# A change to a kernel

A Trainium2 kernel in Tile for eight cores. Each change is traced through the code before it is run; then its result is given, and at the end why.

## The inputs

From the reference program:

~~~python
kernel_name = 'mk_decoder_preln_d1_seqx_r4_b51232'
~~~

The reference program's inputs, by name, type and shape, before any split over the cores:

~~~text
x: bfloat16 [4, 512, 512]
fside_BxS2xS2_0: bfloat16 [4, 512, 512]
ctx_1024: bfloat16 [4, 512, 256]
L0_attn_w_qa: bfloat16 [512, 384]
L0_attn_q_norm_w: bfloat16 [384]
L0_attn_w_qb: bfloat16 [384, 3072]
L0_attn_w_kva: bfloat16 [512, 192]
L0_attn_kv_norm_w: bfloat16 [128]
L0_attn_w_kvb: bfloat16 [128, 4096]
L0_attn_w_o: bfloat16 [2048, 512]
L0_ffn_router_w: bfloat16 [8, 512]
L0_ffn_w1: bfloat16 [8, 512, 128]
L0_ffn_w2: bfloat16 [8, 128, 512]
L0_ffn_w3: bfloat16 [8, 512, 128]
~~~

## The kernel

This version passes the check below.

~~~python
import math
from contextlib import ExitStack
import numpy as np
from concourse import bass, mybir
from concourse.mybir import AluOpType as ALU, ActivationFunctionType as AF, AxisListType as AX
BF = mybir.dt.bfloat16
F32 = mybir.dt.float32
I32 = mybir.dt.int32
def input_shard_spec():
    return {
        "x": (("core_a", "core_b"), None, None),
        "fside_BxS2xS2_0": (("core_a", "core_b"), None, None),
        "ctx_1024": (("core_a", "core_b"), None, None),
    }
def _tables():
    dr = 64
    pos2 = np.arange(0, dr, 2, dtype=np.float32)
    inv = (1.0 / 10000.0 ** (pos2 / dr)).astype(np.float32)
    wl = 2.0 * np.pi / inv
    ramp = np.clip((2048 / wl - 1.0) / 3.0, 0.0, 1.0)
    inv = inv * (1.0 - ramp) + inv / 16.0 * ramp
    fr = np.outer(np.arange(512, dtype=np.float32), inv)
    emb = np.concatenate([fr, fr], axis=-1)
    f = 0.1 * math.log(16.0) + 1.0
    return (np.cos(emb) * f).astype(np.float32), (np.sin(emb) * f).astype(np.float32)
def kernel(tc, ins, outs):
    import ml_dtypes
    nc = tc.nc
    V, S, T, G, SY = nc.vector, nc.scalar, nc.tensor, nc.gpsimd, nc.sync
    bf = ml_dtypes.bfloat16
    SCALE = 1.0 / math.sqrt(192.0)
    MAGIC = float(1.5 * 2 ** 23)
    SAFE = 1e15
    TINY = float(2.0 ** -62)
    x, fs, ctx = ins["x"], ins["fside_BxS2xS2_0"], ins["ctx_1024"]
    out = outs[0]
    OFF = (0, 256, 448, 576)
    cos, sin = _tables()
    qt = np.zeros((2, 128, 2, 256), np.float32)
    kt = np.zeros((128, 2, 512), np.float32)
    mk = np.zeros((2, 128, 64), np.float32)
    am = np.zeros((2, 128, 2, 512), np.float32)
    for hh in range(2):
        kt[hh * 64:hh * 64 + 64, 0] = cos.T
        kt[hh * 64:hh * 64 + 64, 1] = sin.T
    for p in range(2):
        own = 2 * np.arange(256) + p
        for hh in range(2):
            qt[p, hh * 64:hh * 64 + 64, 0] = cos[own].T
            qt[p, hh * 64:hh * 64 + 64, 1] = sin[own].T
        mk[p] = (np.arange(128)[:, None] <= own[None, :64])
        for s in range(2):
            am[p, :, s] = np.where(np.arange(512)[None, :] <= own[s * 128:(s + 1) * 128, None], 0.0, -1e30)
    qt_d = nc.inline_tensor(qt, "qtab")
    kt_d = nc.inline_tensor(kt, "ktab")
    mk_d = nc.inline_tensor(mk.astype(bf), "masktab")
    am_d = nc.inline_tensor(am.astype(bf), "addmask")
    id_d = nc.inline_tensor(np.eye(128, dtype=np.float32).astype(bf), "identbf")
    idf_d = nc.inline_tensor(np.eye(128, dtype=np.float32), "identf")
    rot = np.zeros((128, 128), np.float32)
    for m in range(128):
        if m % 64 < 32:
            rot[m + 32, m] = -1
        else:
            rot[m - 32, m] = 1
    rot_d = nc.inline_tensor(rot.astype(bf), "rottab")
    pid = nc.partition_id()
    par = pid % 2
    b2 = (pid // 2) * 2
    es = ExitStack()
    with es:
        wp = es.enter_context(tc.tile_pool(name="w", bufs=1))
        sb = es.enter_context(tc.tile_pool(name="sb", bufs=1))
        ps = es.enter_context(tc.tile_pool(name="ps", bufs=4, space=bass.MemoryType.PSUM))
        ea = ExitStack()
        wk = ea.enter_context(tc.tile_pool(name="wk", bufs=2))
        sa = ea.enter_context(tc.tile_pool(name="sa", bufs=1))
        def pt(name="pt"):
            return ps.tile([128, 512], F32, tag="a", name=name)
        def ptb(name="ptb"):
            return ps.tile([128, 1024], BF, tag="a", name=name)
        def pt2(name="pt2"):
            return ps.tile([128, 1024], F32, tag="s", bufs=2, name=name)
        xt = [sa.tile([128, 512], BF, name=f"xt{j}") for j in range(4)]
        for j in range(4):
            SY.dma_start(out=xt[j][:], in_=x[0, j * 128:(j + 1) * 128])
        wkva = sa.tile([128, 4, 192], BF, name="wkva")
        S.dma_start(out=wkva[:], in_=ins["L0_attn_w_kva"].rearrange("(p k) d -> p k d", p=128))
        ident = wp.tile([128, 128], BF, name="ident")
        S.dma_start(out=ident[:], in_=id_d[:, :])
        wqa = sa.tile([128, 4, 384], BF, name="wqa")
        S.dma_start(out=wqa[:], in_=ins["L0_attn_w_qa"].rearrange("(p k) d -> p k d", p=128))
        qnw = wp.tile([128, 3], BF, name="qnw")
        G.dma_start(out=qnw[:], in_=ins["L0_attn_q_norm_w"].rearrange("(k p) -> p k", p=128))
        kvw = wp.tile([128, 1], BF, name="kvw")
        G.dma_start(out=kvw[:], in_=ins["L0_attn_kv_norm_w"].rearrange("(p k) -> p k", p=128))
        wqbv = ins["L0_attn_w_qb"].rearrange("(k p) d -> p k d", p=128)
        wq = [sa.tile([128, 3, 768], BF, name=f"wq{g}") for g in range(4)]
        ktab = sa.tile([128, 2, 512], F32, name="ktab_s")
        SY.dma_start(out=ktab[:], in_=kt_d[:, :, :])
        SY.dma_start(out=wq[0][:], in_=wqbv[:, :, 0:768])
        wkvb = wp.tile([128, 16, 256], BF, name="wkvb")
        SY.dma_start(out=wkvb[:], in_=ins["L0_attn_w_kvb"].rearrange("p (h d) -> p h d", h=16))
        rotm = sa.tile([128, 128], BF, name="rotm")
        SY.dma_start(out=rotm[:], in_=rot_d[:, :])
        qtab = sa.tile([128, 2, 256], F32, name="qtab_s")
        SY.dma_start(out=qtab[:], in_=qt_d[bass.ds(par, 1)])
        mask = sa.tile([128, 64], BF, name="mask_s")
        SY.dma_start(out=mask[:], in_=mk_d[bass.ds(par, 1)])
        for g in range(1, 4):
            SY.dma_start(out=wq[g][:], in_=wqbv[:, :, g * 768:(g + 1) * 768])
        fsn = wp.tile([128, 4, 512], BF, name="fsn")
        SY.dma_start(out=fsn[:], in_=fs[0].rearrange("(k p) d -> p k d", p=128))
        dwn = wp.tile([128, 4, 256], BF, name="dwn")
        SY.dma_start(out=dwn[:], in_=ctx[0].rearrange("(k p) d -> p k d", p=128))
        identf = wp.tile([128, 128], F32, name="identf_s")
        SY.dma_start(out=identf[:], in_=idf_d[:, :])
        wo = wp.tile([128, 16, 512], BF, name="wo")
        for g in range(2):
            SY.dma_start(out=wo[:, g * 8:g * 8 + 8], in_=ins["L0_attn_w_o"].rearrange("(h p) d -> p h d", p=128)[:, g * 8:g * 8 + 8])
        xg = x[0].rearrange("(i g) d -> g i d", g=2)
        xo = wp.tile([128, 2, 512], BF, name="xo")
        SY.dma_start(out=xo[:], in_=xg[bass.ds(par, 1)].rearrange("g (s p) d -> p (g s) d", p=128))
        rw = wp.tile([8, 512], BF, name="rw")
        SY.dma_start(out=rw[:], in_=ins["L0_ffn_router_w"][:, :])
        w1 = wp.tile([128, 8, 4, 128], BF, name="w1")
        w3 = wp.tile([128, 8, 4, 128], BF, name="w3")
        w2 = wp.tile([128, 8, 512], BF, name="w2")
        for e in (0, 4):
            SY.dma_start(out=w1[:, e:e + 4], in_=ins["L0_ffn_w1"][e:e + 4].rearrange("e (p k) f -> p e (k f)", p=128))
            SY.dma_start(out=w3[:, e:e + 4], in_=ins["L0_ffn_w3"][e:e + 4].rearrange("e (p k) f -> p e (k f)", p=128))
        SY.dma_start(out=w2[:], in_=ins["L0_ffn_w2"].rearrange("e f d -> f e d"))
        ones = wp.tile([128, 128], BF, name="ones")
        V.memset(ones[:], 1.0)
        onesf = wp.tile([128, 128], F32, name="onesf")
        G.memset(onesf[:], 1.0)
        epsln = wp.tile([128, 1], F32, name="epsln")
        V.memset(epsln[:], 1e-5)
        epsr = wp.tile([128, 1], F32, name="epsr")
        V.memset(epsr[:], 1e-6)
        tiny = wp.tile([128, 1], F32, name="tiny")
        V.memset(tiny[:], TINY)
        magic = wp.tile([128, 1], F32, name="magic")
        V.memset(magic[:], MAGIC)
        LNEXP, SILU = "natural_log_exp_and_others", "silu_and_others"
        S.preload_act_table_set(LNEXP)
        def table(name, ins):
            with tc.issue_after(ins):
                S.preload_act_table_set(name)
        qnwf = wp.tile([128, 3], F32, name="qnwf")
        G.tensor_copy(qnwf[:], qnw[:])
        kvwf = wp.tile([128, 1], F32, name="kvwf")
        G.tensor_copy(kvwf[:], kvw[:])
        def rsqrt(o, i, scale, eps, pool):
            t = pool.tile(list(i.shape), F32, tag=f"rs{i.shape[-1]}", bufs=1 if i.shape[-1] > 1 else 2, name="rs")
            S.activation(out=t[:], in_=i, func=AF.Ln, bias=eps[:, 0:1], scale=scale)
            S.activation(out=o, in_=t[:], func=AF.Exp, scale=-0.5)
        def layernorm(o, i, pool):
            st = pool.tile([128, 6], F32, name="st")
            V.bn_stats(st[:], i)
            mv = pool.tile([128, 2], F32, name="mv")
            V.bn_aggr(mv[:], st[:])
            r = pool.tile([128, 1], F32, name="rst")
            rsqrt(r[:], mv[:, 1:2], 1.0, epsln, pool)
            V.tensor_scalar(out=o, in0=i, scalar1=mv[:, 0:1], scalar2=r[:, 0:1], op0=ALU.subtract, op1=ALU.mult)
        wA = sa.tile([128, 4, 128], BF, name="wA")
        wB = sa.tile([128, 4, 128], BF, name="wB")
        for u in range(2):
            o = 64 * u
            G.tensor_copy(wA[:, :, o:o + 64], wkva[:, :, 128:192])
            G.tensor_scalar(out=wB[:, :, o:o + 32], in0=wkva[:, :, 160:192], scalar1=-1.0, scalar2=None, op0=ALU.mult)
            G.tensor_copy(wB[:, :, o + 32:o + 64], wkva[:, :, 128:160])
        xnT = sa.tile([128, 4, 512], BF, name="xnT")
        for j in range(4):
            xn = wk.tile([128, 512], BF, name="xn")
            layernorm(xn[:], xt[j][:], wk)
            xv = xn[:].rearrange("t (p k) -> t k p", k=4)
            p = ptb()
            for k in range(4):
                T.transpose(p[:, k * 128:(k + 1) * 128], xv[:, k], ident[:])
            S.activation(out=xnT[:, :, j * 128:(j + 1) * 128], in_=p[:, 0:512].rearrange("p (k c) -> p k c", k=4), func=AF.Copy)
        kvT = sa.tile([128, 512], BF, name="kvT")
        krT = sa.tile([128, 512], BF, name="krT")
        pk = pt()
        for k in range(4):
            T.matmul(pk[:], wkva[:, k, 0:128], xnT[:, k], start=(k == 0), stop=(k == 3))
        sq = wk.tile([128, 512], BF, bufs=1, name="sq")
        S.activation(out=sq[:], in_=pk[:], func=AF.Square)
        qan = sa.tile([128, 3, 256], BF, name="qan")
        xown = xnT[:].rearrange("p k (i g) -> p k g i", g=2)
        sq3 = wk.tile([128, 3, 256], BF, bufs=1, name="sq3")
        pqq = pt2("pqq")
        pq = [pqq[:, 0:256], pqq[:, 256:512], pqq[:, 512:768]]
        for r in range(3):
            for k in range(4):
                T.matmul(pq[r], wqa[:, k, r * 128:(r + 1) * 128], xown[:, k, bass.ds(par, 1), :], start=(k == 0), stop=(k == 3))
        S.activation(out=sq3[:], in_=pqq[:, 0:768].rearrange("p (r q) -> p r q", r=3), func=AF.Square)
        pss = pt()
        T.matmul(pss[:], ones[:], sq[:], start=True, stop=True)
        rk = wk.tile([128, 512], F32, bufs=1, name="rk")
        rsqrt(rk[:], pss[:], 1.0 / 128, epsr, wk)
        V.scalar_tensor_tensor(out=kvT[:], in0=pk[:], scalar=kvwf[:, 0:1], in1=rk[:], op0=ALU.mult, op1=ALU.mult)
        pss = pt()
        for r in range(3):
            T.matmul(pss[:, 0:256], ones[:], sq3[:, r], start=(r == 0), stop=(r == 2))
        rq = wk.tile([128, 256], F32, bufs=1, name="rq")
        rsqrt(rq[:], pss[:, 0:256], 1.0 / 384, epsr, wk)
        for r in range(3):
            V.scalar_tensor_tensor(out=qan[:, r], in0=pq[r], scalar=qnwf[:, r:r + 1], in1=rq[:], op0=ALU.mult, op1=ALU.mult)
        pa, pb = pt(), pt()
        for k in range(4):
            T.matmul(pa[:], wA[:, k], xnT[:, k], start=(k == 0), stop=(k == 3))
        for k in range(4):
            T.matmul(pb[:], wB[:, k], xnT[:, k], start=(k == 0), stop=(k == 3))
        ta = wk.tile([128, 512], F32, bufs=1, name="ta")
        tb = wk.tile([128, 512], F32, bufs=1, name="tb")
        V.tensor_tensor(out=ta[:], in0=pa[:], in1=ktab[:, 0], op=ALU.mult)
        V.tensor_tensor(out=tb[:], in0=pb[:], in1=ktab[:, 1], op=ALU.mult)
        G.tensor_tensor(out=krT[:], in0=ta[:], in1=tb[:], op=ALU.add)
        wukT = [sa.tile([128, 8, 128], BF, name=f"wukT{g}") for g in range(2)]
        def wuk(g):
            p = ptb()
            for h in range(8):
                T.transpose(p[:, h * 128:(h + 1) * 128], wkvb[:, g * 8 + h, 0:128], ident[:])
            V.tensor_copy(wukT[g][:], p[:].rearrange("p (h c) -> p h c", h=8))
        qc = [sa.tile([128, 4, 256], BF, name=f"qc{g}") for g in range(4)]
        qr = [sa.tile([128, 2, 256], BF, name=f"qr{g}") for g in range(4)]
        P = [sa.tile([128, 2, 2, 640], BF, name=f"P{g}") for g in range(4)]
        att = [sa.tile([128, 4, 256], BF, name=f"att{g}") for g in range(4)]
        wqr = [sa.tile([128, 3, 4, 64], BF, name=f"wqr{g}") for g in range(4)]
        chk = sa.tile([128, 20], F32, name="chk")
        vn = sa.tile([128, 4, 128], BF, name="vn")
        def Q(g):
            wv = wq[g][:].rearrange("p k (h d) -> p k h d", d=192)
            G.tensor_copy(wqr[g][:], wv[:, :, :, 128:192])
            pr = pt()
            for u in range(2):
                for r in range(3):
                    T.matmul(pr[:, u * 256:(u + 1) * 256], wqr[g][:, r, 2 * u:2 * u + 2].rearrange("p h d -> p (h d)"), qan[:, r], start=(r == 0), stop=(r == 2))
            qraw = wk.tile([128, 2, 256], BF, name="qraw")
            prv = pr[:].rearrange("p (u q) -> p u q", u=2)
            S.activation(out=qraw[:], in_=prv, func=AF.Copy)
            t1 = wk.tile([128, 2, 256], BF, name="rt1")
            V.tensor_tensor(out=t1[:], in0=prv, in1=qtab[:, None, 0].to_broadcast([128, 2, 256]), op=ALU.mult)
            qn = []
            for v in range(2):
                pn = pt()
                for u in range(2):
                    for r in range(3):
                        T.matmul(pn[:, u * 256:(u + 1) * 256], wv[:, r, 2 * v + u, 0:128], qan[:, r], start=(r == 0), stop=(r == 2))
                qn.append(wk.tile([128, 512], BF, name="qn"))
                S.activation(out=qn[v][:], in_=pn[:], func=AF.Copy)
            p2 = pt()
            T.matmul(p2[:], rotm[:], qraw[:].rearrange("p u q -> p (u q)"), start=True, stop=True)
            t2 = wk.tile([128, 2, 256], BF, name="rt2")
            V.tensor_tensor(out=t2[:], in0=p2[:].rearrange("p (u q) -> p u q", u=2), in1=qtab[:, None, 1].to_broadcast([128, 2, 256]), op=ALU.mult)
            V.tensor_tensor(out=qr[g][:], in0=t1[:], in1=t2[:], op=ALU.add)
            for v in range(2):
                pc = pt()
                for u in range(2):
                    T.matmul(pc[:, u * 256:(u + 1) * 256], wukT[g // 2][:, 4 * (g % 2) + 2 * v + u], qn[v][:, u * 256:(u + 1) * 256], start=True, stop=True)
                V.tensor_copy(qc[g][:, 2 * v:2 * v + 2], pc[:].rearrange("p (u q) -> p u q", u=2))
        def SC(g):
            qcv = qc[g][:].rearrange("p (v u) q -> p u v q", u=2)
            for i, kbs in enumerate(((0,), (1,), (2, 3))):
                w = sum(256 - 64 * kb for kb in kbs)
                pp = pt2()
                pv = pp[:].rearrange("p (u z) -> p u z", u=2)[:, :, 0:2 * w].rearrange("p u (v q) -> p u v q", v=2)
                c = {}
                o = 0
                for kb in kbs:
                    n = 256 - 64 * kb
                    c[kb] = pv[:, :, :, o:o + n]
                    o += n
                for kb in kbs:
                    for u in range(2):
                        T.matmul(c[kb][:, u], kvT[:, kb * 128:(kb + 1) * 128], qcv[:, u, :, 64 * kb:256], start=(kb == kbs[0]), stop=False, skip_group_check=True)
                for kb in kbs:
                    for u in range(2):
                        T.matmul(c[kb][:, u], krT[64 * u:64 * u + 64, kb * 128:(kb + 1) * 128], qr[g][64 * u:64 * u + 64, :, 64 * kb:256], start=False, stop=True, skip_group_check=True)
                S.activation(out=P[g][:, :, :, OFF[kbs[0]]:OFF[kbs[0]] + w], in_=pv, func=AF.Exp, scale=SCALE, accum_out=chk[:, g * 3 + i:g * 3 + i + 1])
                for kb in kbs:
                    m = P[g][:].rearrange("p u v q -> p (u v) q")[:, :, OFF[kb]:OFF[kb] + 64]
                    G.tensor_tensor(out=m, in0=m, in1=mask[:, None, :].to_broadcast([128, 4, 64]), op=ALU.mult)
        def PV(g):
            Pf = P[g][:].rearrange("p u v q -> p (u v) q")
            ac = wk.tile([128, 2, 2, 192], BF, name="ac")
            af = ac[:].rearrange("p u v q -> p (u v) q")
            V.tensor_tensor(out=af, in0=Pf[:, :, 64:256], in1=Pf[:, :, 256:448], op=ALU.add)
            V.tensor_tensor(out=af[:, :, 64:192], in0=af[:, :, 64:192], in1=Pf[:, :, 448:576], op=ALU.add)
            V.tensor_tensor(out=af[:, :, 128:192], in0=af[:, :, 128:192], in1=Pf[:, :, 576:640], op=ALU.add)
            for v in range(2):
                pd = pt()
                dv = pd[:].rearrange("p (u q) -> p u q", u=2)
                T.matmul(dv[:, :, 0:64], ones[:], P[g][:, :, v, 0:64], start=True, stop=True, skip_group_check=True)
                T.matmul(dv[:, :, 64:256], ones[:], ac[:, :, v], start=True, stop=True, skip_group_check=True)
                po = pt()
                ov = po[:].rearrange("p (u q) -> p u q", u=2)
                for kb in range(4):
                    T.matmul(ov[:, :, 64 * kb:256], vn[:, kb], P[g][:, :, v, OFF[kb]:OFF[kb] + 256 - 64 * kb], start=(kb == 0), stop=(kb == 3), skip_group_check=True)
                ld = wk.tile([128, 512], F32, name="ld")
                S.activation(out=ld[:], in_=pd[:], func=AF.Ln, bias=tiny[:, 0:1])
                rd = wk.tile([128, 512], F32, name="rd")
                S.activation(out=rd[:], in_=ld[:], func=AF.Exp, scale=-1.0, accum_out=chk[:, 12 + 2 * g + v:13 + 2 * g + v])
                on = wk.tile([128, 512], BF, name="on")
                V.tensor_tensor(out=on[:], in0=po[:], in1=rd[:], op=ALU.mult)
                pu = pt()
                for u in range(2):
                    T.matmul(pu[:, u * 256:(u + 1) * 256], wkvb[:, 4 * g + 2 * v + u, 128:256], on[:, u * 256:(u + 1) * 256], start=True, stop=True)
                V.tensor_copy(att[g][:, 2 * v:2 * v + 2], pu[:].rearrange("p (u q) -> p u q", u=2))
        def side(wn, nk, tag):
            F = nk * 128
            mx = sb.tile([128, nk], F32, name=f"wmax{tag}")
            for k2 in range(0, nk, 2):
                p = ptb()
                for kk in range(2):
                    for o in range(4):
                        T.transpose(p[:, kk * 512 + o * 128:kk * 512 + (o + 1) * 128], wn[:, o, (k2 + kk) * 128:(k2 + kk + 1) * 128], ident[:])
                V.tensor_reduce(out=mx[:, k2:k2 + 2], in_=p[:].rearrange("p (k c) -> p k c", k=2), axis=AX.X, op=ALU.max, apply_absolute_value=True)
            V.tensor_scalar(out=mx[:], in0=mx[:], scalar1=1e-6, scalar2=None, op0=ALU.max)
            lw = sb.tile([128, nk], F32, name=f"lw{tag}")
            S.activation(out=lw[:], in_=mx[:], func=AF.Ln)
            ab = sb.tile([128, 4, F], BF, name=f"ab{tag}")
            sg = sb.tile([128, 4, F], BF, name=f"sg{tag}")
            for o in range(4):
                S.activation(out=ab[:, o], in_=wn[:, o], func=AF.Abs)
                S.activation(out=sg[:, o], in_=wn[:, o], func=AF.Sign)
            return lw, ab, sg
        wuk(0)
        Q(0)
        p = ptb()
        for k in range(4):
            T.transpose(p[:, k * 128:(k + 1) * 128], kvT[:, k * 128:(k + 1) * 128], ident[:])
        S.activation(out=vn[:], in_=p[:, 0:512].rearrange("p (k c) -> p k c", k=4), func=AF.Copy)
        Q(1)
        SC(0)
        wuk(1)
        Q(2)
        SC(1)
        PV(0)
        Q(3)
        SC(2)
        PV(1)
        SC(3)
        PV(2)
        PV(3)
        lw1, ab1, sg1 = side(fsn, 4, "f")
        lw2, ab2, sg2 = side(dwn, 2, "d")
        cs = sa.tile([128, 1], F32, name="cs")
        V.tensor_reduce(out=cs[:], in_=chk[:], axis=AX.X, op=ALU.add)
        pc = pt()
        T.matmul(pc[:, 0:1], onesf[:], cs[:], start=True, stop=True)
        okf = sa.tile([128, 1], F32, name="okf")
        V.tensor_scalar(out=okf[:], in0=pc[:, 0:1], scalar1=SAFE, scalar2=None, op0=ALU.is_le)
        oki = sa.tile([128, 1], I32, name="oki")
        V.tensor_copy(oki[:], okf[:])
        x1 = [sb.tile([128, 512], F32, name=f"x1{s}") for s in range(2)]
        for s in range(2):
            p = pt()
            for h in range(16):
                T.matmul(p[:], att[h // 4][:, h % 4, s * 128:(s + 1) * 128], wo[:, h], start=(h == 0), stop=(h == 15))
            V.tensor_tensor(out=x1[s][:], in0=p[:], in1=xo[:, s], op=ALU.add)
        ok = nc.values_load(oki[0:1, 0:1], min_val=0, max_val=1)
        with tc.If(ok == 0, preferred_fallthrough_block=False):
            amk = sa.tile([128, 2, 512], BF, name="amk")
            SY.dma_start(out=amk[:], in_=am_d[bass.ds(par, 1)])
            for s in range(2):
                n = 256 * (s + 1)
                acc = pt2("acc")
                for h in range(16):
                    g, v, u = h // 4, (h % 4) // 2, h % 2
                    sl = slice(s * 128, (s + 1) * 128)
                    p = pt()
                    T.matmul(p[:, 0:n], qc[g][:, h % 4, sl], kvT[:, 0:n], start=True, stop=False)
                    T.matmul(p[:, 0:n], qr[g][64 * u:64 * u + 64, v, sl], krT[64 * u:64 * u + 64, 0:n], start=False, stop=True)
                    t = wk.tile([128, 512], F32, tag="ld", name="ft")
                    V.tensor_tensor(out=t[:, 0:n], in0=p[:, 0:n], in1=amk[:, s, 0:n], op=ALU.add)
                    mm = wk.tile([128, 4], F32, name="fm")
                    V.tensor_reduce(out=mm[:, 0:1], in_=t[:, 0:n], axis=AX.X, op=ALU.max)
                    V.tensor_scalar(out=t[:, 0:n], in0=t[:, 0:n], scalar1=mm[:, 0:1], scalar2=None, op0=ALU.subtract)
                    e = wk.tile([128, 512], F32, tag="rd", name="fe")
                    S.activation(out=e[:, 0:n], in_=t[:, 0:n], func=AF.Exp, scale=SCALE, accum_out=mm[:, 2:3])
                    V.reciprocal(mm[:, 3:4], mm[:, 2:3])
                    eb = wk.tile([128, 512], BF, tag="on", name="fb")
                    V.tensor_scalar(out=eb[:, 0:n], in0=e[:, 0:n], scalar1=mm[:, 3:4], scalar2=None, op0=ALU.mult)
                    p = ptb()
                    for kb in range(n // 128):
                        T.transpose(p[:, kb * 128:(kb + 1) * 128], eb[:, kb * 128:(kb + 1) * 128], ident[:])
                    et = wk.tile([128, 512], BF, tag="qn", name="fet")
                    V.tensor_copy(et[:, 0:n], p[:, 0:n])
                    po = pt()
                    for kb in range(n // 128):
                        T.matmul(po[:, 0:128], vn[:, kb], et[:, kb * 128:(kb + 1) * 128], start=(kb == 0), stop=(kb == n // 128 - 1))
                    on = wk.tile([128, 512], BF, name="fon", bufs=1)
                    V.tensor_copy(on[:, 0:128], po[:, 0:128])
                    T.matmul(po[:, 128:256], wkvb[:, h, 128:256], on[:, 0:128], start=True, stop=True, skip_group_check=True)
                    V.tensor_copy(on[:, 128:256], po[:, 128:256])
                    T.matmul(acc[:, 0:512], on[:, 128:256], wo[:, h], start=(h == 0), stop=(h == 15))
                V.tensor_tensor(out=x1[s][:], in0=acc[:, 0:512], in1=xo[:, s], op=ALU.add)
        ea.close()
        wk = es.enter_context(tc.tile_pool(name="wk2", bufs=2, reuse_waits="tile"))
        sb = es.enter_context(tc.tile_pool(name="sb2", bufs=1, reuse_waits="tile"))
        def exchange_max(mine, n):
            every = sb.tile([128, 8, n], F32, name=f"ev{n}")
            with tc.collective(replica_groups=[list(range(8))], shared_outs=[every[:]], sems=1) as cc:
                (recv,) = cc.sems
                cc.remote_dma_broadcast_einops(every[:], mine[:], remote_sem=recv, repeat="R p f -> S p R f")
                cc.wait_inc(recv, 16, acquire=[every[:]])
            m = sb.tile([128, n], F32, name=f"evm{n}")
            V.tensor_reduce(out=m[:], in_=every[:, bass.ds(b2, 2), :].rearrange("p r f -> p f r"), axis=AX.X, op=ALU.max)
            return m
        def smooth(mine, lw, n):
            m = exchange_max(mine, n)
            V.tensor_scalar(out=m[:], in0=m[:], scalar1=1e-6, scalar2=None, op0=ALU.max)
            d = sb.tile([128, n], F32, name=f"sm_d{n}")
            S.activation(out=d[:], in_=m[:], func=AF.Ln)
            V.tensor_tensor(out=d[:], in0=d[:], in1=lw[:], op=ALU.subtract)
            s2 = sb.tile([128, 2, n], F32, name=f"sm_s{n}")
            S.activation(out=s2[:, 1], in_=d[:], func=AF.Exp, scale=-0.5)
            S.activation(out=s2[:, 0], in_=d[:], func=AF.Exp, scale=0.5)
            V.tensor_scalar(out=s2[:, 1], in0=s2[:, 1], scalar1=1e6, scalar2=None, op0=ALU.min)
            V.tensor_scalar(out=s2[:, 0], in0=s2[:, 0], scalar1=1e-6, scalar2=None, op0=ALU.max)
            rows = [None, None]
            for q in (1, 0):
                p = pt()
                for k in range(n):
                    T.matmul(p[:, k * 128:(k + 1) * 128], s2[:, q, k:k + 1].to_broadcast([128, 128]), identf[:], start=True, stop=True, skip_group_check=True)
                rows[q] = p
            return rows
        def quant(absv, sgn, row, F, sc, oT, tag):
            y = wk.tile([128, F], F32, tag=f"qy{tag}", bufs=3, name="qy")
            am = wk.tile([128, 2], F32, tag=f"qm{tag}", bufs=3, name="qm")
            V.tensor_tensor_reduce(out=y[:], in0=absv, in1=row, op0=ALU.mult, op1=ALU.max, scale=1.0, scalar=0.0, accum_out=am[:, 0:1])
            V.tensor_scalar(out=sc, in0=am[:, 0:1], scalar1=1e-6, scalar2=1.0 / 127.0, op0=ALU.max, op1=ALU.mult)
            V.reciprocal(am[:, 1:2], sc)
            S.activation(out=y[:], in_=y[:], func=AF.Identity, scale=am[:, 1:2], bias=magic[:, 0:1])
            r = wk.tile([128, F], BF, tag=f"qb{tag}", bufs=3, name="qb")
            V.tensor_scalar(out=r[:], in0=y[:], scalar1=MAGIC, scalar2=127.0, op0=ALU.subtract, op1=ALU.min)
            V.tensor_tensor(out=r[:], in0=r[:], in1=sgn, op=ALU.mult)
            p = ptb()
            nk = F // 128
            for k in range(nk):
                T.transpose(p[:, k * 128:(k + 1) * 128], r[:, k * 128:(k + 1) * 128], ident[:])
            S.activation(out=oT, in_=p[:, 0:F].rearrange("p (k c) -> p k c", k=nk), func=AF.Copy)
        def rowcast(col, n, name):
            p = pt()
            for k in range(n):
                T.matmul(p[:, k * 128:(k + 1) * 128], col[:, k:k + 1].to_broadcast([128, 128]), identf[:], start=True, stop=True, skip_group_check=True)
            r = sb.tile([128, n * 128], F32, name=name)
            return r, S.activation(out=r[:], in_=p[:, 0:n * 128], func=AF.Copy)
        xn2 = [sb.tile([128, 512], F32, name=f"xn2{s}") for s in range(2)]
        axn = [sb.tile([128, 512], F32, name=f"axn{s}") for s in range(2)]
        sxn = [sb.tile([128, 512], BF, name=f"sxn{s}") for s in range(2)]
        am2 = sb.tile([128, 2, 4], F32, name="am2")
        am1 = sb.tile([128, 4], F32, name="am1")
        for s in range(2):
            layernorm(xn2[s][:], x1[s][:], wk)
            p = pt()
            for k in range(4):
                T.transpose(p[:, k * 128:(k + 1) * 128], xn2[s][:, k * 128:(k + 1) * 128], identf[:])
            V.tensor_reduce(out=am2[:, s], in_=p[:].rearrange("p (k c) -> p k c", k=4), axis=AX.X, op=ALU.max, apply_absolute_value=True)
            S.activation(out=axn[s][:], in_=xn2[s][:], func=AF.Abs)
            S.activation(out=sxn[s][:], in_=xn2[s][:], func=AF.Sign)
        V.tensor_tensor(out=am1[:], in0=am2[:, 0], in1=am2[:, 1], op=ALU.max)
        srow, irow = smooth(am1, lw1, 4)
        xqT = sb.tile([128, 4, 256], BF, name="xqT")
        wqT = [sb.tile([128, 4, 128], BF, name=f"wqT{o}") for o in range(4)]
        xsc = sb.tile([128, 2], F32, name="xsc")
        wsc = sb.tile([128, 4], F32, name="wsc")
        for s in range(2):
            quant(axn[s][:], sxn[s][:], irow[:], 512, xsc[:, s:s + 1], xqT[:, :, s * 128:(s + 1) * 128], 4)
        for o in (0, 2, 1, 3):
            quant(ab1[:, o], sg1[:, o], srow[:], 512, wsc[:, o:o + 1], wqT[o][:], 4)
        xrow, last = rowcast(xsc, 2, "xrow")
        table(SILU, last.ins)
        hp = {0: pt2("hg"), 1: pt2("hu")}
        gt = sb.tile([128, 2, 256], F32, name="gt")
        ut = sb.tile([128, 2, 256], F32, name="ut")
        aT = sb.tile([128, 2, 256], F32, name="aT")
        for i in range(2):
            for z, o, dst in ((0, i, gt), (1, i + 2, ut)):
                pz = hp[z][:, i * 512:i * 512 + 256]
                for k in range(4):
                    T.matmul(pz, wqT[o][:, k], xqT[:, k], start=(k == 0), stop=(k == 3))
                V.scalar_tensor_tensor(out=dst[:, i], in0=pz, scalar=wsc[:, o:o + 1], in1=xrow[:], op0=ALU.mult, op1=ALU.mult)
            sg = wk.tile([128, 256], F32, name="sg")
            last = S.activation(out=sg[:], in_=gt[:, i], func=AF.Silu)
            V.tensor_tensor(out=aT[:, i], in0=sg[:], in1=ut[:, i], op=ALU.mult)
        table(LNEXP, last.ins)
        ama = sb.tile([128, 2], F32, name="ama")
        V.tensor_reduce(out=ama[:], in_=aT[:], axis=AX.X, op=ALU.max, apply_absolute_value=True)
        aab = [sb.tile([128, 256], F32, name=f"aab{s}") for s in range(2)]
        asg = [sb.tile([128, 256], BF, name=f"asg{s}") for s in range(2)]
        for s in range(2):
            p = pt()
            for i in range(2):
                T.transpose(p[:, i * 128:(i + 1) * 128], aT[:, i, s * 128:(s + 1) * 128], identf[:])
            S.activation(out=aab[s][:], in_=p[:, 0:256], func=AF.Abs)
            S.activation(out=asg[s][:], in_=p[:, 0:256], func=AF.Sign)
        srow, irow = smooth(ama, lw2, 2)
        aqT = sb.tile([128, 2, 256], BF, name="aqT")
        dqT = sb.tile([128, 2, 512], BF, name="dqT")
        asc = sb.tile([128, 2], F32, name="asc")
        dsc = sb.tile([128, 4], F32, name="dsc")
        for s in range(2):
            quant(aab[s][:], asg[s][:], irow[:, 0:256], 256, asc[:, s:s + 1], aqT[:, :, s * 128:(s + 1) * 128], 2)
        for o in range(4):
            quant(ab2[:, o], sg2[:, o], srow[:, 0:256], 256, dsc[:, o:o + 1], dqT[:, :, o * 128:(o + 1) * 128], 2)
        drow, _ = rowcast(dsc, 4, "drow")
        x2 = [sb.tile([128, 512], F32, name=f"x2{s}") for s in range(2)]
        for s in range(2):
            p = pt()
            for k in range(2):
                T.matmul(p[:], aqT[:, k, s * 128:(s + 1) * 128], dqT[:, k], start=(k == 0), stop=(k == 1))
            t = wk.tile([128, 512], F32, name="t2")
            V.scalar_tensor_tensor(out=t[:], in0=p[:], scalar=asc[:, s:s + 1], in1=drow[:], op0=ALU.mult, op1=ALU.mult)
            V.tensor_tensor(out=x2[s][:], in0=t[:], in1=x1[s][:], op=ALU.add)
        p = ptb()
        rv = rw[:].rearrange("e (p k) -> e k p", k=4)
        for k in range(4):
            T.transpose(p[:, k * 8:(k + 1) * 8], rv[:, k], ident[0:8, 0:8])
        rwT = sb.tile([128, 4, 8], BF, name="rwT")
        V.tensor_copy(rwT[:], p[:, 0:32].rearrange("p (k e) -> p k e", k=4))
        xhT = [sb.tile([128, 4, 128], BF, name=f"xhT{s}") for s in range(2)]
        gg = [sb.tile([128, 8], BF, name=f"gg{s}") for s in range(2)]
        lgs = []
        for s in range(2):
            xn3 = wk.tile([128, 512], F32, name="xn3")
            layernorm(xn3[:], x2[s][:], wk)
            xv = xn3[:].rearrange("t (p k) -> t k p", k=4)
            p = pt()
            for k in range(4):
                T.transpose(p[:, k * 128:(k + 1) * 128], xv[:, k], identf[:])
            pv = p[:].rearrange("p (k c) -> p k c", k=4)
            last = S.activation(out=xhT[s][:], in_=pv, func=AF.Copy)
            xlT = wk.tile([128, 4, 128], BF, name="xlT")
            V.tensor_tensor(out=xlT[:], in0=pv, in1=xhT[s][:], op=ALU.subtract)
            pl = pt()
            for i, src in enumerate((xhT[s], xlT)):
                for k in range(4):
                    T.matmul(pl[:, 0:8], src[:, k], rwT[:, k], start=(i + k == 0), stop=(i == 1 and k == 3))
            lg = wk.tile([128, 8], F32, name="lg")
            V.tensor_copy(lg[:], pl[:, 0:8])
            lgs.append(lg)
        table(SILU, last.ins)
        for s in range(2):
            lg = lgs[s]
            m8 = wk.tile([128, 8], F32, name="m8")
            V.max(out=m8[:], in_=lg[:])
            df = wk.tile([128, 4], F32, name="df")
            V.tensor_tensor(out=df[:, 0:1], in0=m8[:, 0:1], in1=m8[:, 1:2], op=ALU.subtract)
            S.activation(out=df[:, 1:2], in_=df[:, 0:1], func=AF.Tanh, scale=0.5)
            V.tensor_scalar(out=df[:, 2:3], in0=df[:, 1:2], scalar1=-0.5, scalar2=0.5, op0=ALU.mult, op1=ALU.add)
            g1 = wk.tile([128, 8], F32, name="g1")
            V.tensor_scalar(out=g1[:], in0=lg[:], scalar1=m8[:, 1:2], scalar2=df[:, 2:3], op0=ALU.is_ge, op1=ALU.mult)
            g2 = wk.tile([128, 8], F32, name="g2")
            V.tensor_scalar(out=g2[:], in0=lg[:], scalar1=m8[:, 0:1], scalar2=df[:, 1:2], op0=ALU.is_ge, op1=ALU.mult)
            V.tensor_tensor(out=gg[s][:], in0=g1[:], in1=g2[:], op=ALU.add)
        res = [sb.tile([128, 512], BF, name=f"res{s}") for s in range(2)]
        every = [sb.tile([128, 8, 512], BF, name=f"every{s}") for s in range(2)]
        ov = out.rearrange("b (s q g) d -> b g s q d", g=2, q=128)
        for s in range(2):
            py = pt("py")
            hTs = []
            for eh in range(2):
                pz = pt2("pz")
                for e in range(4):
                    for k in range(4):
                        T.matmul(pz[:, e * 128:(e + 1) * 128], w1[:, eh * 4 + e, k], xhT[s][:, k], start=(k == 0), stop=(k == 3), skip_group_check=True)
                sl = wk.tile([128, 512], F32, name="sl")
                S.activation(out=sl[:], in_=pz[:, 0:512], func=AF.Silu)
                for e in range(4):
                    for k in range(4):
                        T.matmul(pz[:, 512 + e * 128:512 + (e + 1) * 128], w3[:, eh * 4 + e, k], xhT[s][:, k], start=(k == 0), stop=(k == 3), skip_group_check=True)
                pg = pt("pg")
                for e in range(4):
                    T.matmul(pg[:, e * 128:(e + 1) * 128], gg[s][:, eh * 4 + e:eh * 4 + e + 1].to_broadcast([128, 128]), ident[:], start=True, stop=True, skip_group_check=True)
                t1 = wk.tile([128, 512], F32, name="t1")
                V.tensor_tensor(out=t1[:], in0=pz[:, 512:1024], in1=sl[:], op=ALU.mult)
                hT = wk.tile([128, 4, 128], BF, name="hT")
                V.tensor_tensor(out=hT[:], in0=pg[:].rearrange("p (e t) -> p e t", e=4), in1=t1[:].rearrange("p (e t) -> p e t", e=4), op=ALU.mult)
                hTs.append(hT)
            for e in range(8):
                T.matmul(py[:], hTs[e // 4][:, e % 4], w2[:, e], start=(e == 0), stop=(e == 7))
            V.tensor_tensor(out=res[s][:], in0=py[:], in1=x2[s][:], op=ALU.add)
            with tc.collective(replica_groups=[list(range(8))], shared_outs=[every[s][:]], sems=1) as cc:
                (recv,) = cc.sems
                cc.remote_dma_broadcast_einops(every[s][:], res[s][:], remote_sem=recv, repeat="R p f -> S p R f")
                cc.wait_inc(recv, 16, acquire=[every[s][:]])
            for b in range(4):
                eng = SY if b % 2 == 0 else S
                eng.dma_start(out=ov[b, :, s].rearrange("g q d -> q g d"), in_=every[s][:, 2 * b:2 * b + 2])
~~~

## The check

Each version is built for the chip and then run in the instruction-level simulator with its race detector on. The run must end, and the outputs must be finite and agree with the reference within bounds. A version can fail by a data race, a semaphore race, a deadlock, NaN or inf, wrong values, a read of memory that it has not written, or a refusal by the build. The simulator fills memory that was never written with NaN and refuses most reads of bytes that still belong to an earlier tile. Tile gives a tile its slot at its first write; tiles of one tag take their slots in the order in which the code first writes them, while other ready work may be reordered; a deadlock over slots is found when the kernel is built.

## Change 1, to the kernel above

~~~diff
--- before.py
+++ after.py
@@ -152,7 +152,7 @@
         kvwf = wp.tile([128, 1], F32, name="kvwf")
         G.tensor_copy(kvwf[:], kvw[:])
         def rsqrt(o, i, scale, eps, pool):
-            t = pool.tile(list(i.shape), F32, tag=f"rs{i.shape[-1]}", bufs=1 if i.shape[-1] > 1 else 2, name="rs")
+            t = pool.tile(list(i.shape), F32, tag={512: "f"}.get(i.shape[-1], f"rs{i.shape[-1]}"), bufs={512: 5, 256: 1}.get(i.shape[-1], 2), name="rs")
             S.activation(out=t[:], in_=i, func=AF.Ln, bias=eps[:, 0:1], scale=scale)
             S.activation(out=o, in_=t[:], func=AF.Exp, scale=-0.5)
         def layernorm(o, i, pool):
@@ -197,7 +197,7 @@
         S.activation(out=sq3[:], in_=pqq[:, 0:768].rearrange("p (r q) -> p r q", r=3), func=AF.Square)
         pss = pt()
         T.matmul(pss[:], ones[:], sq[:], start=True, stop=True)
-        rk = wk.tile([128, 512], F32, bufs=1, name="rk")
+        rk = wk.tile([128, 512], F32, tag="f", bufs=5, name="rk")
         rsqrt(rk[:], pss[:], 1.0 / 128, epsr, wk)
         V.scalar_tensor_tensor(out=kvT[:], in0=pk[:], scalar=kvwf[:, 0:1], in1=rk[:], op0=ALU.mult, op1=ALU.mult)
         pss = pt()
@@ -212,8 +212,8 @@
             T.matmul(pa[:], wA[:, k], xnT[:, k], start=(k == 0), stop=(k == 3))
         for k in range(4):
             T.matmul(pb[:], wB[:, k], xnT[:, k], start=(k == 0), stop=(k == 3))
-        ta = wk.tile([128, 512], F32, bufs=1, name="ta")
-        tb = wk.tile([128, 512], F32, bufs=1, name="tb")
+        ta = wk.tile([128, 512], F32, tag="f", bufs=5, name="ta")
+        tb = wk.tile([128, 512], F32, tag="f", bufs=5, name="tb")
         V.tensor_tensor(out=ta[:], in0=pa[:], in1=ktab[:, 0], op=ALU.mult)
         V.tensor_tensor(out=tb[:], in0=pb[:], in1=ktab[:, 1], op=ALU.mult)
         G.tensor_tensor(out=krT[:], in0=ta[:], in1=tb[:], op=ALU.add)
@@ -225,9 +225,9 @@
             V.tensor_copy(wukT[g][:], p[:].rearrange("p (h c) -> p h c", h=8))
         qc = [sa.tile([128, 4, 256], BF, name=f"qc{g}") for g in range(4)]
         qr = [sa.tile([128, 2, 256], BF, name=f"qr{g}") for g in range(4)]
-        P = [sa.tile([128, 2, 2, 640], BF, name=f"P{g}") for g in range(4)]
+        P = [sa.tile([128, 2, 2, 640], BF, tag="P", bufs=3, name=f"P{g}") for g in range(4)]
         att = [sa.tile([128, 4, 256], BF, name=f"att{g}") for g in range(4)]
-        wqr = [sa.tile([128, 3, 4, 64], BF, name=f"wqr{g}") for g in range(4)]
+        wqr = [sa.tile([128, 3, 4, 64], BF, tag="wqr", bufs=2, name=f"wqr{g}") for g in range(4)]
         chk = sa.tile([128, 20], F32, name="chk")
         vn = sa.tile([128, 4, 128], BF, name="vn")
         def Q(g):
@@ -281,7 +281,7 @@
                 S.activation(out=P[g][:, :, :, OFF[kbs[0]]:OFF[kbs[0]] + w], in_=pv, func=AF.Exp, scale=SCALE, accum_out=chk[:, g * 3 + i:g * 3 + i + 1])
                 for kb in kbs:
                     m = P[g][:].rearrange("p u v q -> p (u v) q")[:, :, OFF[kb]:OFF[kb] + 64]
-                    G.tensor_tensor(out=m, in0=m, in1=mask[:, None, :].to_broadcast([128, 4, 64]), op=ALU.mult)
+                    (V if g == 3 else G).tensor_tensor(out=m, in0=m, in1=mask[:, None, :].to_broadcast([128, 4, 64]), op=ALU.mult)
         def PV(g):
             Pf = P[g][:].rearrange("p u v q -> p (u v) q")
             ac = wk.tile([128, 2, 2, 192], BF, name="ac")
@@ -290,24 +290,27 @@
             V.tensor_tensor(out=af[:, :, 64:192], in0=af[:, :, 64:192], in1=Pf[:, :, 448:576], op=ALU.add)
             V.tensor_tensor(out=af[:, :, 128:192], in0=af[:, :, 128:192], in1=Pf[:, :, 576:640], op=ALU.add)
             for v in range(2):
-                pd = pt()
-                dv = pd[:].rearrange("p (u q) -> p u q", u=2)
+                if g < 2:
+                    pd, po = pt(), pt()
+                    pd, po = pd[:], po[:]
+                else:
+                    pz = pt2()
+                    pd, po = pz[:, 0:512], pz[:, 512:1024]
+                dv = pd.rearrange("p (u q) -> p u q", u=2)
                 T.matmul(dv[:, :, 0:64], ones[:], P[g][:, :, v, 0:64], start=True, stop=True, skip_group_check=True)
                 T.matmul(dv[:, :, 64:256], ones[:], ac[:, :, v], start=True, stop=True, skip_group_check=True)
-                po = pt()
-                ov = po[:].rearrange("p (u q) -> p u q", u=2)
+                ov = po.rearrange("p (u q) -> p u q", u=2)
                 for kb in range(4):
                     T.matmul(ov[:, :, 64 * kb:256], vn[:, kb], P[g][:, :, v, OFF[kb]:OFF[kb] + 256 - 64 * kb], start=(kb == 0), stop=(kb == 3), skip_group_check=True)
-                ld = wk.tile([128, 512], F32, name="ld")
-                S.activation(out=ld[:], in_=pd[:], func=AF.Ln, bias=tiny[:, 0:1])
-                rd = wk.tile([128, 512], F32, name="rd")
+                ld = wk.tile([128, 512], F32, tag="f", bufs=5, name="ld")
+                S.activation(out=ld[:], in_=pd, func=AF.Ln, bias=tiny[:, 0:1])
+                rd = wk.tile([128, 512], F32, tag="f", bufs=5, name="rd")
                 S.activation(out=rd[:], in_=ld[:], func=AF.Exp, scale=-1.0, accum_out=chk[:, 12 + 2 * g + v:13 + 2 * g + v])
                 on = wk.tile([128, 512], BF, name="on")
-                V.tensor_tensor(out=on[:], in0=po[:], in1=rd[:], op=ALU.mult)
-                pu = pt()
+                V.tensor_tensor(out=on[:], in0=po, in1=rd[:], op=ALU.mult)
                 for u in range(2):
-                    T.matmul(pu[:, u * 256:(u + 1) * 256], wkvb[:, 4 * g + 2 * v + u, 128:256], on[:, u * 256:(u + 1) * 256], start=True, stop=True)
-                V.tensor_copy(att[g][:, 2 * v:2 * v + 2], pu[:].rearrange("p (u q) -> p u q", u=2))
+                    T.matmul(pd[:, u * 256:(u + 1) * 256], wkvb[:, 4 * g + 2 * v + u, 128:256], on[:, u * 256:(u + 1) * 256], start=True, stop=True, skip_group_check=True)
+                V.tensor_copy(att[g][:, 2 * v:2 * v + 2], pd.rearrange("p (u q) -> p u q", u=2))
         def side(wn, nk, tag):
             F = nk * 128
             mx = sb.tile([128, nk], F32, name=f"wmax{tag}")
@@ -323,8 +326,9 @@
             ab = sb.tile([128, 4, F], BF, name=f"ab{tag}")
             sg = sb.tile([128, 4, F], BF, name=f"sg{tag}")
             for o in range(4):
-                S.activation(out=ab[:, o], in_=wn[:, o], func=AF.Abs)
-                S.activation(out=sg[:, o], in_=wn[:, o], func=AF.Sign)
+                G.tensor_scalar(out=sg[:, o], in0=wn[:, o], scalar1=0.0, scalar2=2.0, op0=ALU.is_ge, op1=ALU.mult)
+                G.tensor_scalar(out=sg[:, o], in0=sg[:, o], scalar1=1.0, scalar2=None, op0=ALU.subtract)
+                V.tensor_tensor(out=ab[:, o], in0=wn[:, o], in1=sg[:, o], op=ALU.mult)
             return lw, ab, sg
         wuk(0)
         Q(0)
@@ -341,11 +345,34 @@
         Q(3)
         SC(2)
         PV(1)
+        lw1, ab1, sg1 = side(fsn, 4, "f")
         SC(3)
         PV(2)
+        x1 = [sb.tile([128, 512], F32, name=f"x1{s}") for s in range(2)]
+        xn2 = [sb.tile([128, 512], F32, name=f"xn2{s}") for s in range(2)]
+        axn = [sb.tile([128, 512], F32, name=f"axn{s}") for s in range(2)]
+        sxn = [sb.tile([128, 512], BF, name=f"sxn{s}") for s in range(2)]
+        am2 = sb.tile([128, 2, 4], F32, name="am2")
+        am1 = sb.tile([128, 4], F32, name="am1")
+        def after_attention(s, acc):
+            V.tensor_tensor(out=x1[s][:], in0=acc, in1=xo[:, s], op=ALU.add)
+            layernorm(xn2[s][:], x1[s][:], wk)
+            p = pt()
+            for k in range(4):
+                T.transpose(p[:, k * 128:(k + 1) * 128], xn2[s][:, k * 128:(k + 1) * 128], identf[:])
+            V.tensor_reduce(out=am2[:, s], in_=p[:].rearrange("p (k c) -> p k c", k=4), axis=AX.X, op=ALU.max, apply_absolute_value=True)
+            S.activation(out=axn[s][:], in_=xn2[s][:], func=AF.Abs)
+            S.activation(out=sxn[s][:], in_=xn2[s][:], func=AF.Sign)
+        def W(s, hs):
+            for h in hs:
+                T.matmul(wacc[s][:], att[h // 4][:, h % 4, s * 128:(s + 1) * 128], wo[:, h], start=(h == 0), stop=(h == 15))
+        wacc = [pt(), pt()]
+        W(0, range(8))
+        W(1, range(8))
+        lw2, ab2, sg2 = side(dwn, 2, "d")
         PV(3)
-        lw1, ab1, sg1 = side(fsn, 4, "f")
-        lw2, ab2, sg2 = side(dwn, 2, "d")
+        W(0, range(8, 12))
+        W(1, range(8, 12))
         cs = sa.tile([128, 1], F32, name="cs")
         V.tensor_reduce(out=cs[:], in_=chk[:], axis=AX.X, op=ALU.add)
         pc = pt()
@@ -354,12 +381,9 @@
         V.tensor_scalar(out=okf[:], in0=pc[:, 0:1], scalar1=SAFE, scalar2=None, op0=ALU.is_le)
         oki = sa.tile([128, 1], I32, name="oki")
         V.tensor_copy(oki[:], okf[:])
-        x1 = [sb.tile([128, 512], F32, name=f"x1{s}") for s in range(2)]
-        for s in range(2):
-            p = pt()
-            for h in range(16):
-                T.matmul(p[:], att[h // 4][:, h % 4, s * 128:(s + 1) * 128], wo[:, h], start=(h == 0), stop=(h == 15))
-            V.tensor_tensor(out=x1[s][:], in0=p[:], in1=xo[:, s], op=ALU.add)
+        for s in range(2):
+            W(s, range(12, 16))
+            after_attention(s, wacc[s][:])
         ok = nc.values_load(oki[0:1, 0:1], min_val=0, max_val=1)
         with tc.If(ok == 0, preferred_fallthrough_block=False):
             amk = sa.tile([128, 2, 512], BF, name="amk")
@@ -373,12 +397,12 @@
                     p = pt()
                     T.matmul(p[:, 0:n], qc[g][:, h % 4, sl], kvT[:, 0:n], start=True, stop=False)
                     T.matmul(p[:, 0:n], qr[g][64 * u:64 * u + 64, v, sl], krT[64 * u:64 * u + 64, 0:n], start=False, stop=True)
-                    t = wk.tile([128, 512], F32, tag="ld", name="ft")
+                    t = wk.tile([128, 512], F32, tag="f", bufs=5, name="ft")
                     V.tensor_tensor(out=t[:, 0:n], in0=p[:, 0:n], in1=amk[:, s, 0:n], op=ALU.add)
                     mm = wk.tile([128, 4], F32, name="fm")
                     V.tensor_reduce(out=mm[:, 0:1], in_=t[:, 0:n], axis=AX.X, op=ALU.max)
                     V.tensor_scalar(out=t[:, 0:n], in0=t[:, 0:n], scalar1=mm[:, 0:1], scalar2=None, op0=ALU.subtract)
-                    e = wk.tile([128, 512], F32, tag="rd", name="fe")
+                    e = wk.tile([128, 512], F32, tag="f", bufs=5, name="fe")
                     S.activation(out=e[:, 0:n], in_=t[:, 0:n], func=AF.Exp, scale=SCALE, accum_out=mm[:, 2:3])
                     V.reciprocal(mm[:, 3:4], mm[:, 2:3])
                     eb = wk.tile([128, 512], BF, tag="on", name="fb")
@@ -391,12 +415,12 @@
                     po = pt()
                     for kb in range(n // 128):
                         T.matmul(po[:, 0:128], vn[:, kb], et[:, kb * 128:(kb + 1) * 128], start=(kb == 0), stop=(kb == n // 128 - 1))
-                    on = wk.tile([128, 512], BF, name="fon", bufs=1)
+                    on = wk.tile([128, 256], BF, name="fon", bufs=1)
                     V.tensor_copy(on[:, 0:128], po[:, 0:128])
                     T.matmul(po[:, 128:256], wkvb[:, h, 128:256], on[:, 0:128], start=True, stop=True, skip_group_check=True)
                     V.tensor_copy(on[:, 128:256], po[:, 128:256])
                     T.matmul(acc[:, 0:512], on[:, 128:256], wo[:, h], start=(h == 0), stop=(h == 15))
-                V.tensor_tensor(out=x1[s][:], in0=acc[:, 0:512], in1=xo[:, s], op=ALU.add)
+                after_attention(s, acc[:, 0:512])
         ea.close()
         wk = es.enter_context(tc.tile_pool(name="wk2", bufs=2, reuse_waits="tile"))
         sb = es.enter_context(tc.tile_pool(name="sb2", bufs=1, reuse_waits="tile"))
@@ -415,11 +439,10 @@
             d = sb.tile([128, n], F32, name=f"sm_d{n}")
             S.activation(out=d[:], in_=m[:], func=AF.Ln)
             V.tensor_tensor(out=d[:], in0=d[:], in1=lw[:], op=ALU.subtract)
+            V.tensor_scalar(out=d[:], in0=d[:], scalar1=2.0 * math.log(1e-6), scalar2=None, op0=ALU.max)
             s2 = sb.tile([128, 2, n], F32, name=f"sm_s{n}")
             S.activation(out=s2[:, 1], in_=d[:], func=AF.Exp, scale=-0.5)
             S.activation(out=s2[:, 0], in_=d[:], func=AF.Exp, scale=0.5)
-            V.tensor_scalar(out=s2[:, 1], in0=s2[:, 1], scalar1=1e6, scalar2=None, op0=ALU.min)
-            V.tensor_scalar(out=s2[:, 0], in0=s2[:, 0], scalar1=1e-6, scalar2=None, op0=ALU.max)
             rows = [None, None]
             for q in (1, 0):
                 p = pt()
@@ -427,7 +450,7 @@
                     T.matmul(p[:, k * 128:(k + 1) * 128], s2[:, q, k:k + 1].to_broadcast([128, 128]), identf[:], start=True, stop=True, skip_group_check=True)
                 rows[q] = p
             return rows
-        def quant(absv, sgn, row, F, sc, oT, tag):
+        def quant(absv, sgn, row, F, sc, oT, tag, eng):
             y = wk.tile([128, F], F32, tag=f"qy{tag}", bufs=3, name="qy")
             am = wk.tile([128, 2], F32, tag=f"qm{tag}", bufs=3, name="qm")
             V.tensor_tensor_reduce(out=y[:], in0=absv, in1=row, op0=ALU.mult, op1=ALU.max, scale=1.0, scalar=0.0, accum_out=am[:, 0:1])
@@ -436,7 +459,7 @@
             S.activation(out=y[:], in_=y[:], func=AF.Identity, scale=am[:, 1:2], bias=magic[:, 0:1])
             r = wk.tile([128, F], BF, tag=f"qb{tag}", bufs=3, name="qb")
             V.tensor_scalar(out=r[:], in0=y[:], scalar1=MAGIC, scalar2=127.0, op0=ALU.subtract, op1=ALU.min)
-            V.tensor_tensor(out=r[:], in0=r[:], in1=sgn, op=ALU.mult)
+            eng.tensor_tensor(out=r[:], in0=r[:], in1=sgn, op=ALU.mult)
             p = ptb()
             nk = F // 128
             for k in range(nk):
@@ -448,19 +471,6 @@
                 T.matmul(p[:, k * 128:(k + 1) * 128], col[:, k:k + 1].to_broadcast([128, 128]), identf[:], start=True, stop=True, skip_group_check=True)
             r = sb.tile([128, n * 128], F32, name=name)
             return r, S.activation(out=r[:], in_=p[:, 0:n * 128], func=AF.Copy)
-        xn2 = [sb.tile([128, 512], F32, name=f"xn2{s}") for s in range(2)]
-        axn = [sb.tile([128, 512], F32, name=f"axn{s}") for s in range(2)]
-        sxn = [sb.tile([128, 512], BF, name=f"sxn{s}") for s in range(2)]
-        am2 = sb.tile([128, 2, 4], F32, name="am2")
-        am1 = sb.tile([128, 4], F32, name="am1")
-        for s in range(2):
-            layernorm(xn2[s][:], x1[s][:], wk)
-            p = pt()
-            for k in range(4):
-                T.transpose(p[:, k * 128:(k + 1) * 128], xn2[s][:, k * 128:(k + 1) * 128], identf[:])
-            V.tensor_reduce(out=am2[:, s], in_=p[:].rearrange("p (k c) -> p k c", k=4), axis=AX.X, op=ALU.max, apply_absolute_value=True)
-            S.activation(out=axn[s][:], in_=xn2[s][:], func=AF.Abs)
-            S.activation(out=sxn[s][:], in_=xn2[s][:], func=AF.Sign)
         V.tensor_tensor(out=am1[:], in0=am2[:, 0], in1=am2[:, 1], op=ALU.max)
         srow, irow = smooth(am1, lw1, 4)
         xqT = sb.tile([128, 4, 256], BF, name="xqT")
@@ -468,9 +478,9 @@
         xsc = sb.tile([128, 2], F32, name="xsc")
         wsc = sb.tile([128, 4], F32, name="wsc")
         for s in range(2):
-            quant(axn[s][:], sxn[s][:], irow[:], 512, xsc[:, s:s + 1], xqT[:, :, s * 128:(s + 1) * 128], 4)
+            quant(axn[s][:], sxn[s][:], irow[:], 512, xsc[:, s:s + 1], xqT[:, :, s * 128:(s + 1) * 128], 4, G)
         for o in (0, 2, 1, 3):
-            quant(ab1[:, o], sg1[:, o], srow[:], 512, wsc[:, o:o + 1], wqT[o][:], 4)
+            quant(ab1[:, o], sg1[:, o], srow[:], 512, wsc[:, o:o + 1], wqT[o][:], 4, G if o in (0, 2) else V)
         xrow, last = rowcast(xsc, 2, "xrow")
         table(SILU, last.ins)
         hp = {0: pt2("hg"), 1: pt2("hu")}
@@ -503,9 +513,9 @@
         asc = sb.tile([128, 2], F32, name="asc")
         dsc = sb.tile([128, 4], F32, name="dsc")
         for s in range(2):
-            quant(aab[s][:], asg[s][:], irow[:, 0:256], 256, asc[:, s:s + 1], aqT[:, :, s * 128:(s + 1) * 128], 2)
+            quant(aab[s][:], asg[s][:], irow[:, 0:256], 256, asc[:, s:s + 1], aqT[:, :, s * 128:(s + 1) * 128], 2, G)
         for o in range(4):
-            quant(ab2[:, o], sg2[:, o], srow[:, 0:256], 256, dsc[:, o:o + 1], dqT[:, :, o * 128:(o + 1) * 128], 2)
+            quant(ab2[:, o], sg2[:, o], srow[:, 0:256], 256, dsc[:, o:o + 1], dqT[:, :, o * 128:(o + 1) * 128], 2, G if o < 2 else V)
         drow, _ = rowcast(dsc, 4, "drow")
         x2 = [sb.tile([128, 512], F32, name=f"x2{s}") for s in range(2)]
         for s in range(2):
~~~

### Trace

1. Hunks in order:
- `rsqrt`: 512-wide scratch goes to tag "f", bufs 5; 256-wide keeps "rs256" with 1, 1-wide keeps "rs1" with 2.
- `rk`, `ta`, `tb`, `ld`, `rd`, `ft`, `fe`: tag "f", bufs 5.
- `P`: four tiles over 3 slots. `wqr`: four tiles over 2 slots.
- Causal mask multiply for g=3 moves to `V`.
- `PV`: g<2 takes two "a" tiles, g>=2 one two-bank "s" tile; `pu` is gone and its matmuls write `pd`.
- `side`: sign from `is_ge` on `G`, absolute value by a product on `V`; both calls move earlier.
- `x1`, `xn2`, `axn`, `sxn`, `am2`, `am1` move to the first `sb` pool; `after_attention`, `W` and `wacc` are new.
- The If branch ends in `after_attention`; `fon` is 256 wide.
- `smooth`: the clamp moves into the log domain. `quant`: sign product on `G` or `V`. The old normalisation loop is removed.

2. Tag "f". First writes in code order: the `rsqrt` scratch t (its `Ln` precedes the write of `rk`), `rk`, `ta`, `tb`, which is four of five slots. Then the `PV` trips: `ld` takes slot five, `rd` takes the slot of t, which is free after the `Exp` that fills `rk`. The next `ld` takes the slot of `rk`, free after `kvT` is written. The next `rd` needs `ta`, free after `krT`. Can a trip need a slot that only itself can free? One trip holds `ld` and `rd`, and `ld` dies at the `Exp`; so no. In the If, `ft` and `fe` hold two at a time. Every shape is [128,512] F32 and every call says bufs=5. A 1-wide call in `wk2` gives "rs1" and 2, as before.

3. `P` slots. `P[0]`, `P[1]`, `P[2]` are first written in SC(0), SC(1), SC(2). `P[3]` is first written by the `Exp` of SC(3) and must wait for the readers of `P[0]`, all in PV(0), which stands before Q(3). PV(0) needs `P[0]`, `vn` and `wkvb`, none of them waiting for SC(3). The If branch reads `qc`, `qr`, `kvT`, `krT` and `vn`, not `P`. `wqr[2]` waits for the matmuls of Q(0) and `wqr[3]` for those of Q(1); both are earlier. No cycle forms.

4. PV on PSUM. For g=2, `pz[:, 0:512]` is 2048 bytes, exactly one bank, and `pz[:, 512:1024]` the next; `pd` and `po` never share one. Does the second use of `pd` destroy data still needed? `pd` is read by `S.activation(out=ld[:], in_=pd, func=AF.Ln, ...)`. The overwriting matmul reads `on`, which depends on `rd`, which depends on `ld`; the read has completed through data alone. The two new matmuls each have start=True on disjoint halves. The Trainium skill says in its PSUM page that start clears bits over the bank but not data, and neither half is accumulated later, so both products stay. `att` then copies all 512 columns, all written.

"s" supply: SC(3) takes three tiles in turn, PV(2) two, PV(3) two, over two slots. Each is freed by its own `Exp` or `att` copy, so the order moves on. PSUM is 4 + 2·2 = 8 banks, unchanged.

5. `wacc`. Its two "a" tiles are first written by `W(0, range(8))` and `W(1, range(8))` after PV(2), and stay until `after_attention` reads them. That leaves two "a" slots. Who else asks meanwhile? `side(dwn, 2, "d")` runs k2=0 only, one `ptb`; PV(3) uses `pt2`; `pc` is one; `after_attention(0)` takes one `p` for its transposes. Each is freed by its own reader, none of which needs `wacc[1]` complete. So two slots suffice.

Accumulation: start only at h=0, stop only at h=15, heads 0-7, 8-11, 12-15, each once. Each bank holds one open group; the matmuls in between write other slots, so no foreign start clears its bits. `att[2]` is written in PV(2) before heads 8-11 and `att[3]` in PV(3) before heads 12-15.

6. `side`. For w>=0: 1·2-1 = 1; for w<0: 0·2-1 = -1; the product is |w|, exact in bf16. At w=0 the sign is now 1 instead of 0, but the quantised magnitude is 0, so the product stays 0. Operands are SBUF, as GpSimd needs. The read of `sg` by `V` is a tracked cross-engine dependency. `G` works in place at equal partitions, so no core reads what another core wrote. In `quant`, `r` and `sgn` are SBUF tiles too (`sxn`, `sg1`, `asg`, `sg2`); no PSUM operand reaches `G`.

7. `smooth`. d is raised to at least 2·ln(1e-6) = -27.631. Then exp(-0.5·d) is at most 1e6 and exp(0.5·d) at least 1e-6, the removed bounds. Below the bound both forms give the same constants, apart from table error. Values agree.

8. Names and control flow. `after_attention` closes over `wk`, which is rebound to `wk2` later; all its calls come before `ea.close()`, so it uses the open pool. `x1`, `xn2` and the rest are created before the first call, and `wacc` before the first `W`. On the usual path the unconditional calls write `am2`, `axn`, `sxn`; with ok == 0 the If rewrites all of them for both s, x1 included. The later `am1` and `quant` reads follow either way. Inside the If one head holds `p`, the transpose `p` and `po`, and `wacc` is dead by then; the final `p` finds a slot. `fon` is used to column 256 only.

9. Space. Removed from the first phase: `P` 5120, `wqr` 2·1536, three "f" tiles 6144, `fon` 512; 14848 bytes. Added: `xn2` 4096, `axn` 4096, `sxn` 2048 and two small tiles. The first phase shrinks, and in the second the same tiles only moved from `sb2` to `sb`.

10. Remaining places. The V mask for g=3 has two SBUF inputs starting at partition 0, so the quadrant hang condition does not arise. `chk` has 12 + 8 columns, all written before `cs`. Abs, Sign, Ln and Exp stay between the same table loads.

11. Forecast: no step leaves an open fault. The riskiest new access is the long life of `wacc` in a four-slot tag; it is closed by `pz = pt2()` for g>=2, which keeps PV(3) off that tag. A smaller doubt is whether the builder takes `is_ge` on GpSimd, for which the Trainium skill gives no rule. The version should pass.

Verdict before the run: it passes the check (chance of passing: 86 in 100).

### Result

The version passed the check.

## Why change 1 passed

A near version was refused by the build:

~~~text
ValueError: Not enough space for pool "sa" with 95.5625 kb per partition, max_allocated=0 in MemoryType.SB. There was 92.59375 kb per partition left
Pool allocated at kernel.py:87
~~~

From that version to this one:

~~~diff
--- before.py
+++ after.py
@@ -226,7 +226,7 @@
         qc = [sa.tile([128, 4, 256], BF, name=f"qc{g}") for g in range(4)]
         qr = [sa.tile([128, 2, 256], BF, name=f"qr{g}") for g in range(4)]
-        P = [sa.tile([128, 2, 2, 640], BF, name=f"P{g}") for g in range(4)]
+        P = [sa.tile([128, 2, 2, 640], BF, tag="P", bufs=3, name=f"P{g}") for g in range(4)]
         att = [sa.tile([128, 4, 256], BF, name=f"att{g}") for g in range(4)]
-        wqr = [sa.tile([128, 3, 4, 64], BF, name=f"wqr{g}") for g in range(4)]
+        wqr = [sa.tile([128, 3, 4, 64], BF, tag="wqr", bufs=2, name=f"wqr{g}") for g in range(4)]
         chk = sa.tile([128, 20], F32, name="chk")
         vn = sa.tile([128, 4, 128], BF, name="vn")
@@ -327,7 +327,7 @@
             sg = sb.tile([128, 4, F], BF, name=f"sg{tag}")
             for o in range(4):
-                V.tensor_scalar(out=ab[:, o], in0=wn[:, o], scalar1=0.0, scalar2=None, op0=ALU.abs_max)
                 G.tensor_scalar(out=sg[:, o], in0=wn[:, o], scalar1=0.0, scalar2=2.0, op0=ALU.is_ge, op1=ALU.mult)
                 G.tensor_scalar(out=sg[:, o], in0=sg[:, o], scalar1=1.0, scalar2=None, op0=ALU.subtract)
+                V.tensor_tensor(out=ab[:, o], in0=wn[:, o], in1=sg[:, o], op=ALU.mult)
             return lw, ab, sg
         wuk(0)
~~~

Pool "sa" fits because the P and wqr tiles now rotate. `P = [... tag="P", bufs=3 ...]` keeps three slots of 2·2·640·2 = 5120 bytes instead of four. `tag="wqr", bufs=2` keeps two slots of 3·4·64·2 = 1536 bytes instead of four. Together they free 8192 bytes, or 8 KiB.

The near version was refused because pool "sa" wanted 95.5625 KiB where 92.59375 KiB was left, 2.96875 KiB too much. Without the two tags the change shrinks the first phase by only 6656 bytes (three "f" slots and `fon`), while `xn2`, `axn` and `sxn` put 10240 bytes into `sb`. With the tags "sa" comes to 87.5625 KiB. By this sum either tag alone would also fit, wqr with 0.03125 KiB to spare; those versions were not run. The kernel before the change kept these normalisation tiles in "sb2", opened after `ea.close()`.

Sharing is safe. `P[3]` waits for PV(0), which stands before SC(3), and `wqr[2]` and `wqr[3]` wait for the matmuls of Q(0) and Q(1). Nothing earlier waits for the new tiles.

The rule, that a pool must fit in what is left, comes from the message; sharing slots by tag is in the code.

On a chip. No chip run of this version is shown, and a pass in the simulator leaves that open.

The trace in hindsight. The forecast was right. Step 9 decided it: 5120 + 3072 + 6144 + 512 = 14848 bytes leave and about 10.3 kB arrive, so the first phase shrinks below a kernel that already fitted. Steps 2 and 3 closed the cost of that saving, the waits for shared slots.

One phrase in step 3 is false: "the readers of `P[0]`, all in PV(0)". The mask multiply in SC(0) reads `P[0]` as well, through `in0=m`; it also stands before SC(3), so the conclusion is untouched. Step 1 is also wrong to list `x1` among the tiles that move to the first `sb` pool: the kernel before the change already took it from there, and only its line moved earlier. Step 9 rightly leaves `x1` out of the bytes added.

Step 11 ranked `wacc` as the riskiest access, whereas the near run shows that space was the tight place. Its doubt about `is_ge` on GpSimd is settled for the build and the simulator only.

To carry over. When a change moves tiles into a pool that lives at the same time as a nearly full one, add the bytes gained and lost in that phase. Where tags pay for them, check that every reader of the first tile stands before the write that reuses its slot.
